# A change to a kernel

A Trainium2 kernel in raw Bass. Each change is traced through the code before it is run; then its result is given, and at the end why.

## The inputs

The reference program's inputs, by name, type and shape:

~~~text
L0_attn_x: float32 [4, 1024, 256]
L0_attn_Wq: float32 [256, 256]
L0_attn_Wk: float32 [256, 256]
L0_attn_Wv: float32 [256, 256]
L0_attn_Wf1: float32 [256, 32]
L0_attn_Wf2: float32 [32, 256]
L0_attn_Wbeta: float32 [256, 8]
L0_attn_Wog1: float32 [256, 32]
L0_attn_Wog2: float32 [32, 256]
L0_attn_norm_w: float32 [256]
L0_attn_Wo: float32 [256, 256]
L0_ffn_w1: float32 [8, 1024, 256]
L0_ffn_w2: float32 [8, 256, 512]
L0_ffn_router_w: float32 [8, 256]
~~~

## The kernel

This version passes the check below. Parts that the changes do not touch are left out, as marked.

~~~python
import numpy as np
from contextlib import ExitStack
import concourse.bass as bass
from concourse import mybir
F32 = mybir.dt.float32
I32 = mybir.dt.int32
U32 = mybir.dt.uint32
ALU = mybir.AluOpType
ACT = mybir.ActivationFunctionType
AX = mybir.AxisListType
P = 128
BATCH, SEQ, DIM = 4, 1024, 256
TOKENS = BATCH * SEQ
KCH = DIM // P
EXPERTS, INNER, TOPK = 8, 512, 2
TILES = TOKENS // P
ICH = INNER // P
LN_EPS = 1e-5
SLOTS = TOKENS * TOPK // P + EXPERTS - 1
PAIRS = SLOTS // 2
assert SLOTS == 2 * PAIRS + 1
SPARE_TILES = EXPERTS - 1
READY = 4
ROOM = TOKENS + P
XS_SPARE = EXPERTS * ROOM
XS_ROWS = XS_SPARE + SPARE_TILES * P
XW = DIM + 4
SUM_ROWS = TOKENS + (EXPERTS + SPARE_TILES) * P
GROUPS = 4
GT = TOKENS // P // GROUPS
HEADS, HD = 8, 32
HQ = P // HD
CHAINS = (HEADS // HQ) * BATCH
RANK = 32
EPS = 1e-6
CT = 16
SUB = 2 * CT
UN = 16
PT = CT * UN
PASSES = SEQ // PT
GS = CT + 1
LEVELS = (8, 4, 2, 1)
LW, RW = 16, 24
LOW, PAIR = 3, 2
FE = 12 * CT // 2
# ... lines 46 to 57 left out
        def _(sp):
            for x in runs[0::3]:
                sp.sem_clear(x)
        @block.scalar
        def _(act):
            for x in runs[1::3]:
                act.sem_clear(x)
        @block.vector
        def _(dve):
            for x in runs[2::3]:
                dve.sem_clear(x)
def ffn_constants():
# ... lines 70 to 73 left out
    e = np.arange(EXPERTS)
    row = np.concatenate([
        (e[None, :] < e[:, None]).ravel(),
        e, e * ROOM,
        np.arange(TOKENS // P) * P, np.arange(SLOTS),
# ... lines 79 to 84 stand in the diff
def refine(dve, link, root, var, tmp):
    link(dve.tensor_tensor(tmp[:, :], root[:, :], root[:, :], ALU.mult))
# ... lines 87 to 97 stand in the diff
            sb(n, [P, GT, EXPERTS]) for n in ("prob", "rank", "both", "slot", "pick"))
        self.tmax, self.tsum = sb("tmax", [P, GT]), sb("tsum", [P, GT])
        self.beats, self.ties = sb("beats", [P, GT * 64]), sb("ties", [P, GT * 64])
        self.sel, self.upto = sb("sel", [P, TOPK, GT, EXPERTS]), sb("upto", [P, EXPERTS, GT])
        self.slot_f, self.wtop = sb("slot_f", [P, TOPK, GT]), sb("wtop", [P, TOPK, GT])
        self.p_t, self.p_g, self.p_c = banks[0:2], banks[2:4], banks[4:6]
        (self.s_stat, self.s_var, self.s_ln, self.s_std, self.s_xn, self.s_tr, self.s_xt, self.s_gate, self.s_sub, self.s_exp,
         self.s_both, self.s_cnt, self.s_rows, self.s_own) = (
            sem("r_" + n) for n in "stat var ln std xn tr xt gate sub exp both cnt rows own".split())
# ... lines 107 to 114 left out
    def lasting(sb, cst):
        return {"lower": sb("lower", [P, P]), "ones": sb("ones", [P, P]), "row": sb("row", [P, cst["row"].shape[1]]),
                "part": sb("part", [P, 1 + GT]), "next": sb("next", [P, EXPERTS])}
# ... lines 118 to 192 left out
        before = r.p_c[0][:, 0:GT * EXPERTS].rearrange("p (i e) -> p i e", e=EXPERTS)
# ... lines 194 to 222 left out
    def gate_tensor(self, pe, g):
        r, b = self, g % len(self.rows)
        def gate(i):
# ... lines 226 to 243 left out
    def count_tensor(self, pe, g):
        r = self
        pe.wait_ge(r.s_both, g + 1)
        if g > 0:
            pe.wait_ge(r.s_rows, g)
# ... lines 249 to 269 stand in the diff
        cnt, ntile, tend, room = (tb(n, [P, EXPERTS]) for n in ("cnt", "ntile", "tend", "room"))
        done, tile_f = tb("done", [P, SLOTS, EXPERTS]), tb("tile_f", [P, SLOTS])
        def link(ins):
            r.link(dve, ins)
        dve.tensor_copy(t.tail[:, :], r.next[0:1, :]).then_inc(t.s_tail, 1)
# ... lines 275 to 282 left out
        link(dve.tensor_reduce(t.tab_f[:, :], done[:, :, :], AX.X, ALU.add))
        dve.tensor_scalar(t.tab_f[:, :], t.tab_f[:, :], float(EXPERTS - 1), None, ALU.min)
        link(dve.tensor_tensor(done[:, :, :], done[:, :, :], room[:, :].unsqueeze(1).to_broadcast(big), ALU.mult))
        link(dve.tensor_reduce(tile_f[:, :], done[:, :, :], AX.X, ALU.add))
        link(dve.tensor_tensor(tile_f[:, :], tile_f[:, :], r.COUNT, ALU.add))
# ... lines 288 to 301 stand in the diff
        def sb(name, shape, dt=F32, at=ctx):
            return at.enter_context(nc.sbuf_tensor(f"{tag}_{name}", shape, dt))
        def sem(name):
            sems.append(ctx.enter_context(nc.semaphore(f"{tag}_{name}")))
            return sems[-1]
        psum = [ctx.enter_context(nc.psum_tensor(f"{tag}_bank{i}", [P, 512], F32)) for i in range(8)]
        ident, rw = sb("ident", [P, P]), sb("rw", [P, KCH, EXPERTS])
        wts = Weights(sb, sem)
        table = Table(sb, sem)
        with ExitStack() as rctx:
            def rb(name, shape, dt=F32):
                return sb(name, shape, dt, rctx)
# ... lines 314 to 322 stand in the diff
                    for g in range(GROUPS):
                        for b in range(BATCH):
                            sp.dma_start(x[g][:, 2 * b:2 * b + 2, :], x_in[b * SEQ + g * PT:b * SEQ + (g + 1) * PT, :].rearrange("(i p) d -> p i d", p=P)).then_inc(s_x[g], 16)
                        if g == 0:
                            sp.dma_start(ident[:, :], a["ident"]).then_inc(s_cst, 16)
                            sp.dma_start(rw[:, :, :], a["rwt"]).then_inc(s_cst, 16)
                            Routing.load(sp, lasting, a, s_cst)
                    for g in range(GROUPS):
# ... lines 331 to 340 stand in the diff
                def _(dve):
                    dve.wait_ge(s_cst, 16 * 6)
                    r.link(dve, Routing.start(dve, lasting))
                    for g in range(GROUPS + 1):
                        if g < GROUPS:
                            dve.wait_ge(s_x[g], 16 * BATCH)
                            for i in range(GT):
                                r.stats_vector(dve, x[g], i)
                            r.moments_vector(dve, g)
                        if g > 0:
                            r.logits_vector(dve, g - 1)
                        if g < GROUPS:
                            r.norm_vector(dve, g, x[g])
                        if g > 0:
                            r.choose_vector(dve, g - 1)
                    table.vector(dve, r, rb)
                @block.scalar
                def _(act):
                    act.preload_act_table_set("natural_log_exp_and_others")
                    for g in range(GROUPS + 1):
                        if g < GROUPS:
                            r.std_scalar(act, g)
                        if g > 0:
                            r.choose_scalar(act, g - 1)
                        if g < GROUPS:
                            r.turn_scalar(act, g)
                @block.tensor
                def _(pe):
                    pe.wait_ge(s_cst, 16 * 6)
                    for g in range(GROUPS + 1):
                        if g > 0:
                            r.count_tensor(pe, g - 1)
                        if g < GROUPS:
# ... lines 374 to 386 stand in the diff
def ffn_second(nc, tag, a, table, x2, out, xs, pool_sems):
    with ExitStack() as ctx:
        sems = []
        def sb(name, shape, dt=F32, at=ctx):
            return at.enter_context(nc.sbuf_tensor(f"{tag}_{name}", shape, dt))
        def sem(name):
            sems.append(ctx.enter_context(nc.semaphore(f"{tag}_{name}")))
            return sems[-1]
        psum = [ctx.enter_context(nc.psum_tensor(f"{tag}_bank{i}", [P, 512], F32)) for i in range(8)]
        ident, s_copy = sb("ident", [P, P]), sem("copy")
        def copy_out(sp):
            for g in range(GROUPS):
                rows = slice(g * TOKENS // GROUPS, (g + 1) * TOKENS // GROUPS)
# ... lines 400 to 404 left out
class Weights:
    def __init__(self, sb, sem):
        self.w1, self.w2 = sb("w1", [P, EXPERTS * KCH * 2 * INNER]), sb("w2", [P, EXPERTS * ICH * DIM])
        self.s = sem("w")
    def load(self, sp, a, which):
        for e in which:
            if e > 0:
                sp.wait_ge(self.s, 32 * e)
            sp.dma_start(self.w1[:, e * 2048:(e + 1) * 2048].rearrange("p (k f) -> p k f", k=KCH), a["w1t"][e]).then_inc(self.s, 16)
            sp.dma_start(self.w2[:, e * 1024:(e + 1) * 1024].rearrange("p (k f) -> p k f", k=ICH), a["w2t"][e]).then_inc(self.s, 16)
def token_rows(t, first, count):
    return t[first:first + count * P, :].rearrange("(i p) d -> p i d", p=P)
# ... lines 417 to 439 stand in the diff
            def load(m, b):
                if not early(m):
                    sp.wait_ge(s_xT, m - 1)
                    sp.wait_ge(s_wt, m - 1)
                t = sp.value_load(table.tile[0:1, bass.ds(m, 1)], min_val=0, max_val=XS_SPARE // P + SPARE_TILES - 1)
                sp.dma_start(rows[b][:, :], xs[bass.ds(t * P, P), :]).then_inc(s_in[b], 16)
            sp.dma_start(ident[:, :], a["ident"]).then_inc(s_id, 16)
# ... lines 447 to 464 left out
        def _(pe):
            def turn_rows(m, j, b):
                pe.wait_ge(s_in[b], 16 * j + 16)
                if not early(m):
                    pe.wait_ge(s_xTs, m - 1)
# ... lines 470 to 498 stand in the diff
            def expert(m):
                return pe.value_load(table.expert[0:1, bass.ds(m, 1)], min_val=0, max_val=EXPERTS - 1)
            def step(j, b, last=False):
                m = 2 * j + b
# ... lines 503 to 513 stand in the diff
            turn_rows(0, 0, 0)
            step(0, 0)
            step(0, 1)
            with pe.Fori(1, PAIRS) as j:
# ... lines 518 to 542 stand in the diff
                dve.wait_ge(s_in[b], 16 * j + 16)
                if not early(m):
                    dve.wait_ge(s_ys, m - 1)
                dve.tensor_tensor(first[b][:, :], rows[b][:, DIM + 3:DIM + 4], table.tab_f[:, bass.ds(m, 1)], ALU.is_equal).then_inc(s_first, 1)
                dve.tensor_copy(place_f[b][:, :], rows[b][:, DIM:DIM + 1]).then_inc(s_place, 1)
                dve.wait_ge(s_first, m + 1)
                dve.scalar_tensor_tensor(out=weight[b][:, :], in0=first[b][:, :], scalar=rows[b][:, DIM + 1:DIM + 2], in1=rows[b][:, DIM + 2:DIM + 3],
                                         op0=ALU.mult, op1=ALU.add).then_inc(s_wt, 1)
            def weigh(m, j, b):
                dve.wait_ge(s_y, m + 1)
# ... lines 553 to 556 left out
                dve.wait_ge(s_wt, m + 1)
                dve.tensor_scalar(yout[b][:, :], p_y[b], weight[b][:, 0:1], None, ALU.mult).then_inc(s_ys, 1)
# ... lines 559 to 573 stand in the diff
            for b in range(2):
                step(2 + b, 1, b)
            with dve.Fori(2, PAIRS) as j:
# ... lines 577 to 581 left out
        def _(pool):
            def step(m, j, b):
                pool.wait_ge(s_ys, m + 1)
                if not (isinstance(m, int) and m == 0):
                    pool.wait_ge(s_out[1 - b], 16 * j if b == 0 else 16 * j + 16)
                pool.sem_inc(s_go, 1)
                pool.indirect_dma_start(total, bass.IndirectOffsetOnAxis(ap=place[b][:, 0:1], axis=0), yout[b][:, :], None,
                                        compute_op=ALU.add).then_inc(s_out[b], 16)
            for b in range(2):
                step(b, 0, b)
            with pool.Fori(1, PAIRS) as j:
                for b in range(2):
                    step(2 * j + b, j, b)
            step(SLOTS - 1, PAIRS, 0)
            for b in range(2):
                pool.wait_ge(s_out[b], 16 * (PAIRS + 1 - b))
def attn_constants():
    c = {}
    p = np.arange(P)
    c["headsum"] = (p[:, None] // HD == p[None, :] // HD).astype(np.float32)
    hc = np.zeros((P, HD), np.float32)
    hc[p, p // HD] = 1.0
    c["headcol"] = hc
    sel = np.zeros((HEADS, 2, P), np.float32)
# ... lines 606 to 611 stand in the diff
    with ExitStack() as ctx:
        def last(name, shape, dt=F32):
            return ctx.enter_context(nc.sbuf_tensor(f"at_{name}", shape, dt))
        kept = []
        psum = [ctx.enter_context(nc.psum_tensor(f"at_bank{i}", [P, 512], F32)) for i in range(2)]
        wide = ctx.enter_context(nc.psum_tensor("at_wide", [P, 1024], F32))
        psum += [wide[:, 0:512], wide[:, 512:1024]]
        psum += [ctx.enter_context(nc.psum_tensor(f"at_bank{i}", [P, 512], F32)) for i in range(4, 8)]
        wq, wk, wv, wo = (last(n, [P, KCH, DIM]) for n in ("wq", "wk", "wv", "wo"))
        nw, rw = last("nw", [P, KCH]), last("rw", [P, KCH, EXPERTS])
        wcat = last("wcat", [P, KCH, FG])
        wrank = last("wrank", [P, DIM])
        ident, headsum, headcol = last("ident", [P, P]), last("headsum", [P, P]), last("headcol", [P, HD])
        epsk, eps4 = last("epsk", [P, 1]), last("eps4", [P, 1])
        mask = last("mask", [P, UN * GS])
        lasting = Routing.lasting(last, cst)
        k, v, gt = (last(n, [P, CHAINS, PT]) for n in ("k", "v", "gt"))
        qb = last("qb", [P, 2, CHAINS, PT])
        kb, q = qb[:, 0, :, :], qb[:, 1, :, :]
# ... lines 631 to 636 stand in the diff
        for n in ("w", "init", "stat", "in0", "in1"):
            kept.append(ctx.enter_context(nc.semaphore(f"at_{n}")))
        s_w, s_init, s_stat, *s_x = kept
        begin = ctx.enter_context(ExitStack())
        first_rows = {n: begin.enter_context(nc.sbuf_tensor(f"begin_{n}", [P, BATCH * PT // P, DIM], F32)) for n in ("xa", "ya")}
        first_rows["stats"] = begin.enter_context(nc.sbuf_tensor("begin_stats", [P, BATCH * PT // P, 6], F32))
        with nc.Block() as block:
            @block.sync
            def _(sp):
                for b in range(BATCH):
                    sp.dma_start(first_rows["xa"][:, 2 * b:2 * b + 2, :], token_rows(x1, b * SEQ, PT // P)).then_inc(s_x[b // 2], 16)
                for dst, src in ((wq, "wq"), (wk, "wk"), (wv, "wv"), (wo, "wo"), (wcat, "wcat"), (rw, "rwt")):
                    sp.dma_start(dst[:, :, :], w[src]).then_inc(s_w, 16)
                sp.dma_start(wrank[0:RANK, :], w["wf2"]).then_inc(s_w, 16)
                sp.dma_start(wrank[RANK:2 * RANK, :], w["wog2"]).then_inc(s_w, 16)
                sp.dma_start(wrank[2 * RANK:FG, :], cst["negsel"]).then_inc(s_w, 16)
                sp.dma_start(nw[:, :], w["nw"]).then_inc(s_w, 16)
# ... lines 654 to 659 stand in the diff
                dve.memset(eps4[:, :], 4 * EPS)
                dve.memset(mask[:, :], 1.0).then_inc(s_init, 1)
# ... lines 662 to 673 stand in the diff
        env = locals()
        def emission(tag):
            scope, sems = ExitStack(), []
            def sb(name, shape, dt=F32, at=scope):
                return at.enter_context(nc.sbuf_tensor(f"{tag}_{name}", shape, dt))
            def sem(name):
                sems.append(scope.enter_context(nc.semaphore(f"{tag}_{name}")))
# ... lines 681 to 703 stand in the diff
                    between(nc, sb, sem, psum, s, nxt, env, b, routing)
                clear(nc, sems)
        scope, sb, sem, sems = emission("begin")
        with scope:
            between(nc, sb, sem, psum, None, 0, env, {"o": None, "xr": None, **first_rows}, routing)
# ... lines 709 to 717 left out
def between(nc, sb, sem, psum, prev, nxt, env, z, routing):
    (x2, xs, wq, wk, wo, wcat, wrank, ident, headsum, epsk, eps4, k, q, kb, gt, xT, fg, lf, table, pool_sems) = (
        env[n] for n in ("x2 xs wq wk wo wcat wrank ident headsum epsk eps4 k q kb gt xT fg lf table pool_sems").split())
    o, xr, xa, ya, stats = (z[n] for n in ("o", "xr", "xa", "ya", "stats"))
    ends, begins = prev is not None, nxt is not None
    NT = BATCH * PT // P
    JOBS = [(t, w, g, c) for t, w in ((k, wk), (q, wq)) for g, c in QUARTERS]
    SQUARES = [psum[i] for i in (3, 2, 0, 1)]
    def rows(t, n, b, first=0):
        return t[bass.ds(first + b * SEQ + n * PT, PT), :].rearrange("(i p) d -> p i d", p=P)
    with ExitStack() as scope:
        def tb(name, shape, dt=F32):
            return sb(name, shape, dt, at=scope)
# ... lines 731 to 734 left out
        s_st = sem("st")
# ... lines 736 to 738 left out
        s_y, s_sqy, s_ssy, s_ly, s_ry, s_yn, s_wo, s_out = (sem("y" + n) for n in ("y", "sq", "ss", "l", "r", "n", "wo", "out"))
        s_f, s_a, s_e, s_l, s_lf, s_zero = (sem(n) for n in ("f", "a", "e", "l", "lf", "lz"))
        s_sq, s_ss, s_n1, s_n2, s_kn, s_bb, s_kb = (sem(n) for n in ("sq", "ss", "n1", "n2", "kn", "bb", "kb"))
# ... lines 742 to 749 stand in the diff
                stores = 0
                if ends:
                    for b in range(BATCH):
                        sp.wait_ge(s_out, 2 * b + 2)
# ... lines 754 to 760 stand in the diff
            @block.gpsimd
            def _(pool):
                if ends:
                    for j, (g, c) in enumerate(QUARTERS):
                        pool.wait_ge(s_y, j + 1)
                        if j >= 2:
                            pool.wait_ge(s_ssy, j - 1)
                        pool.tensor_tensor(sqy[j % 2][:, :], both(o, g, c), both(o, g, c), ALU.mult).then_inc(s_sqy, 1)
                if begins:
                    for j, (g, c) in enumerate(QUARTERS):
                        pool.wait_ge(s_ev, j + 1)
# ... lines 772 to 783 stand in the diff
                    t, w, g, c = JOBS[j]
                    if j >= 3:
                        pe.wait_ge(s_ev, j - 2)
                    for kc in range(KCH):
# ... lines 788 to 801 left out
                if ends:
                    pe.wait_ge(s_yn, 4)
                    for i in range(NT):
                        b, half = i // 2, i % 2
# ... lines 806 to 916 left out
            def _(dve):
# ... lines 918 to 967 left out
                if begins:
                    dve.wait_ge(s_bt, 1)
                    dve.tensor_scalar(fg[2 * RANK:FG, :], fg[2 * RANK:FG, :], 1.0, None, ALU.add).then_inc(s_beta, 1)
                    for j, (g, c) in enumerate(QUARTERS):
                        dve.wait_ge(s_n2, j + 1)
                        dve.tensor_tensor(both(k, g, c), both(k, g, c), rn[j % 2][:, :], ALU.mult).then_inc(s_kn, 1)
                        dve.wait_ge(s_kn, j + 1)
                        dve.wait_ge(s_bb, j + 1)
# ... lines 976 to 982 stand in the diff
    with ExitStack() as outer:
        a_sb = sb("a_sb", [P, CHAINS * UN, PAIR * RW], at=outer)
        a_top = sb("a_top", [P, CHAINS * UN, RW], at=outer)
        s_tk, s_tst = sem("tk"), [sem(f"tst{i}") for i in range(2)]
        fsum = [sb(f"fsum{i}", [P, UN // 4 * FE], at=outer) for i in range(2)]
        tk = sb("tk", [P, HQ, FE], at=outer)
        def chain(n):
            return n // 2 + HALVES * (n % 2)
        def regroup(sp, n):
            c = chain(n)
            sp.wait_ge(s_tst[n % 2], 16 * 4 * (n // 2 + 1))
            sp.dma_start(tk[c * UN:(c + 1) * UN, :, :], f_scr[c].rearrange("h (u x) -> u h x", u=UN)).then_inc(s_tk, 16)
        with ExitStack() as scope:
            def tb(name, shape):
                return sb(name, shape, at=scope)
# ... lines 998 to 1014 left out
            s_A, s_At, s_ts, s_go = sem("A"), sem("At"), sem("ts"), sem("ago")
# ... lines 1016 to 1034 left out
            with nc.Block() as block:
# ... lines 1036 to 1221 left out
                def _(sp):
                    for n in range(CHAINS):
                        if n > 0:
                            regroup(sp, n - 1)
                        sp.wait_ge(s_tse, n + 1)
# ... lines 1227 to 1236 stand in the diff
    ng, tm = tb("ng", [P, HQ * HS]), tb("tm", [P, HQ * HS])
    aq = tb("aq", [P, CT, HQ, SUB])
    zz, pr = tb("zz", [P, HQ * CT * CT]), tb("pr", [P, 3, HQ * CT * CT])
    s_zero, s_one, s_tp, s_ev, s_fine = sem("zero"), sem("one"), sem("tp"), sem("gev"), sem("fine")
# ... lines 1241 to 1243 left out
    KEYS, GROUPS = 4 * LOW, 6 * LOW
# ... lines 1245 to 1271 left out
        return bass.AP(tensor=tk, offset=first, ap=[[HQ * FE, P]] + inner)
    def inverse(eng):
        n = [0]
        def step(ins):
            n[0] += 1
            ins.then_inc(s_inv, 1)
            if n[0] > 1:
                eng.wait_ge(s_inv, n[0] - 1)
        for size, m in enumerate(SIZES):
# ... lines 1281 to 1309 left out
            def xmult(kk):
                rows = m - kk
                out = blk(tm, m, m, 0, m) if kk == 0 else pv[kk % 3][:, :, 0:rows, :]
                return eng.tensor_tensor(out, blk(tm, m + kk, rows, m + kk, m, di=0), z[:, :, kk:kk + 1, :].to_broadcast([P, blocks, rows, m]), ALU.mult)
            def xadd(kk):
                rows = m - kk
                out = blk(tm, m + kk, rows, 0, m)
                return eng.tensor_tensor(out, out, pv[kk % 3][:, :, 0:rows, :], ALU.add)
            product(zmult, zadd)
            product(xmult, xadd)
        assert n[0] == STEPS
    with nc.Block() as block:
# ... lines 1322 to 1330 stand in the diff
                if n >= 8:
                    pe.wait_ge(s_ev, n - 7)
                for cc in range(4):
                    t = pe.transpose(psum[n % 8][:, cc * P:(cc + 1) * P], column(n, cc), ident[:, :])
                t.then_inc(s_tp, 1)
            for n in range(12):
                if n == 0:
                    pe.wait_ge(s_ev, GROUPS)
# ... lines 1339 to 1358 left out
                for cc in range(4):
                    src = aq[:, 4 * n + cc, :, :] if n < 4 else tc[:, 4 * (n - 4) + cc, :, :]
# ... lines 1361 to 1363 left out
        def _(act):
            def zeros(shape):
                return bass.AP(tensor=mask, offset=0, ap=[[UN * GS, P]] + [[0, n] for n in shape])
# ... lines 1367 to 1379 left out
            for n in range(GROUPS):
# ... lines 1381 to 1384 left out
                bank = psum[n % 8][:, :].rearrange("p (c h l i) -> p h c l i", c=4, h=HQ, l=2)
                parts = [(slice(0, P), level - 1)] if level > 0 else [(slice(0, P // 2), 0), (slice(P // 2, P), 1)]
                for cc, cnt, isq, row0, i0, l0, width in runs(n):
                    for part, l in parts:
                        src = bank[part, :, cc:cc + cnt, l, l0:l0 + width]
# ... lines 1390 to 1417 left out
        def _(dve):
            dve.memset(tm[:, :].rearrange("p (h j s) -> p h j s", h=HQ, s=SUB + 1)[:, :, :, 0:1], 1.0).then_inc(s_one, 1)
            dve.wait_ge(s_tk, 16 * CHAINS)
            dst = bass.AP(tensor=tm, offset=SUB, ap=[[HQ * HS, P], [4 * (SUB + 1), HQ * CT // 2], [2 * (SUB + 1), 2]])
            dve.tensor_copy(dst, sums(0, [[12, HQ * CT // 2], [1, 2]])).then_inc(s_diag, 1)
            dst = bass.AP(tensor=ng, offset=2 * SUB, ap=[[HQ * HS, P], [4 * (SUB + 1), HQ * CT // 2], [SUB, 2], [1, 2]])
            dve.tensor_copy(dst, sums(6, [[12, HQ * CT // 2], [2, 2], [1, 2]])).then_inc(s_fine, 1)
            dve.wait_ge(s_one, 1)
            dve.wait_ge(s_diag, 1)
            inverse(dve)
def scan(nc, sb, sem, psum, s, env, z, nxt):
    k, q, kb, v, eg, ek, ta, S = (env[n] for n in "k q kb v eg ek ta S".split())
    o, xa, stats, s_pre, s_nxt = (z[n] for n in ("o", "xa", "stats", "pre", "nxt"))
    NT = BATCH * PT // P
# ... lines 1432 to 1434 left out
    with ExitStack() as scope:
        def tb(name, shape):
            return sb(name, shape, at=scope)
# ... lines 1438 to 1443 left out
        R, U, D, dS = ([tb(f"{n}{i}", [P, HC, HD]) for i in range(2)] for n in ("R", "U", "D", "dS"))
        b_p = [psum[f][:, 0:HC * RO].rearrange("p (c x) -> p c x", c=HC) for f in range(2)]
        b_u = [psum[2 + f][:, 0:HC * HD] for f in range(2)]
        s_pad, s_go = sem("pad"), sem("go")
        s_kq, s_kd, s_kr, s_ta, s_vi = sem("kq"), sem("kd"), sem("kr"), sem("ta"), sem("vi")
# ... lines 1449 to 1458 stand in the diff
                sp.wait_ge(s_pre, 16 * BATCH)
            @block.gpsimd
            def _(pool):
# ... lines 1462 to 1521 left out
            def _(act):
                for f in range(2):
                    act.sem_inc(s_O[f], 1)
                def stage(u, b, first):
                    if not first:
                        act.wait_ge(s_d[1], u - 1)
                    row = ta[:, bass.ds(u, 1), :, :].rearrange("p a c j -> p (a c) j")
                    act.copy(tu[b][:, :, :], row[:, :, 0:SUB])
                    act.copy(ar[b][:, :, 0:CT], row[:, :, SUB:KQ]).then_inc(s_ta, 1)
                def step(u, b, first, last):
                    for f in range(2):
                        act.wait_ge(s_u[f], u + 1)
                        if not (isinstance(u, int) and u == 0):
                            act.wait_ge(s_d[f], u)
                        act.copy(U[f][:, :, :].rearrange("p c v -> p (c v)"), b_u[f]).then_inc(s_U[f], 1)
                    for f in range(2):
                        act.wait_ge(s_dS[f], u + 1)
                        act.copy(o[:, HC * f:HC * f + HC, bass.ds(u * CT, CT)], b_p[f][:, :, SUB:KQ]).then_inc(s_O[f], 1)
                    if not last:
                        stage(u + 2, b, False)
# ... lines 1542 to 1551 left out
            def _(dve):
# ... lines 1553 to 1555 left out
                def step(u, b, last, row=None):
# ... lines 1557 to 1572 left out
                    for f in range(2):
# ... lines 1574 to 1578 left out
                        dve.tensor_tensor(S[:, ch, :], D[f][:, :, :], dS[f][:, :, :], ALU.add).then_inc(s_S[f], 1)
# ... lines 1580 to 1585 left out
                with dve.Fori(1, STAT // 2) as j:
                    for b in range(2):
                        step(2 * j + b, b, False)
                if nxt is not None:
                    dve.wait_ge(s_nxt, 16 * BATCH)
# ... lines 1591 to 1599 stand in the diff
                    dve.wait_ge(s_stat, NT)
def pool_dma_semaphores(nc, ctx, tag):
    return {n: ctx.enter_context(nc.semaphore(f"{tag}_{n}")) for n in ("scat", "out0", "out1")}
def macaron(nc, a, x, out):
    def scratch(name, shape):
        return nc.dram_tensor(name, shape, F32, kind="Internal").ap()
# ... lines 1606 to 1612 stand in the diff
        table = Table(sb, lambda n: ctx.enter_context(nc.semaphore(f"table_{n}")))
        attn(nc, x1, x2, xs, a, scratch("f", [CHAINS, HQ, UN * FE]), table, pool_sems[1])
        ffn_second(nc, "ffn2", a, table, x2, out, xs, pool_sems[1])
# ... lines 1616 to 1642 left out
~~~

## The check

Each version is built for the chip and then run in the instruction-level simulator with its race detector on. The run must end, and the outputs must be finite and agree with the reference within bounds. A version can fail by a data race, a semaphore race, a deadlock, NaN or inf, wrong values, a read of memory that it has not written, or a refusal by the build. The simulator fills memory that was never written with NaN and refuses most reads of bytes that still belong to an earlier tile.

## Change 1, to the kernel above

~~~diff
--- before.py
+++ after.py
@@ -79,6 +79,10 @@
     ]).astype(np.float32)
     c["row"] = np.repeat(row[None, :], P, 0)
     p = np.arange(P, dtype=np.float32)[:, None]
+    empty = np.zeros((EXPERTS + SPARE_TILES, P, XW), np.float32)
+    empty[:, :, DIM] = TOKENS + np.arange((EXPERTS + SPARE_TILES) * P).reshape(-1, P)
+    empty[:, :, XW - 1] = -1.0
+    c["empty"] = empty
     i = np.arange(GT, dtype=np.float32)[None, :]
     c["part"] = np.concatenate([p, p + SEQ * (i // (GT // BATCH)) + P * (i % (GT // BATCH))], 1).astype(np.float32)
     return c
@@ -87,11 +91,10 @@
     link(dve.scalar_tensor_tensor(out=tmp[:, :], in0=tmp[:, :], scalar=-0.5, in1=var[:, :], op0=ALU.mult, op1=ALU.mult))
     link(dve.scalar_tensor_tensor(out=root[:, :], in0=tmp[:, :], scalar=1.5, in1=root[:, :], op0=ALU.add, op1=ALU.mult))
 class Routing:
-    def __init__(self, lasting, sb, sem, banks, rw, ident, buffers):
+    def __init__(self, lasting, sb, sem, banks, rw, ident, rows, slot_u):
         self.rw, self.ident = rw, ident
         self.lower, self.ones, self.row, self.part, self.next = (lasting[n] for n in ("lower", "ones", "row", "part", "next"))
-        self.rows = [sb(f"rows{i}", [P, GT, XW]) for i in range(buffers)]
-        self.slot_u = [sb(f"slot_u{i}", [P, TOPK, GT], U32) for i in range(buffers)]
+        self.rows, self.slot_u = rows, slot_u
         self.stats, self.xt = sb("stats", [P, GT, 6]), [sb(f"xt{i}", [P, KCH, P]) for i in range(2)]
         self.mean, self.var, self.rstd, self.dm = (sb(n, [P, GT]) for n in ("mean", "var", "rstd", "dm"))
         self.prob, self.rank, self.both, self.slot, self.pick = (
@@ -249,21 +252,16 @@
         flat = r.both[:, :, :].rearrange("p i e -> p (i e)")
         pe.matmul(r.p_c[0][:, 0:GT * EXPERTS], r.lower[:, :], flat, start=True, stop=True).then_inc(r.s_cnt, 1)
         pe.matmul(r.p_c[1][:, 0:GT * EXPERTS], r.ones[:, :], flat, start=True, stop=True).then_inc(r.s_cnt, 1)
-    def scatter(self, pool, b, i, c, xs, s_scat):
-        pool.indirect_dma_start(xs, bass.IndirectOffsetOnAxis(ap=self.slot_u[b][:, c, i:i + 1], axis=0),
-                                self.rows[b][:, i, :], None).then_inc(s_scat, 16)
+def scatter(pool, rows, slot_u, xs, s_scat):
+    for i in range(GT):
+        for c in range(TOPK):
+            pool.indirect_dma_start(xs, bass.IndirectOffsetOnAxis(ap=slot_u[:, c, i:i + 1], axis=0), rows[:, i, :], None).then_inc(s_scat, 16)
 class Table:
     def __init__(self, sb, sem):
         self.tab_f = sb("tab_f", [P, SLOTS])
         self.expert, self.tile = sb("tab_e", [1, SLOTS], I32), sb("tab_t", [1, SLOTS], I32)
         self.tail = sb("tail", [1, EXPERTS], I32)
-        self.s_tab, self.s_tail, self.s_zero = sem("t_tab"), sem("t_tail"), sem("t_zero")
-    def empty(self, pool, rows, part):
-        pool.memset(rows[:, :, :], 0.0).then_inc(self.s_zero, 1)
-        pool.wait_ge(self.s_zero, 1)
-        for i in range(EXPERTS + SPARE_TILES):
-            pool.tensor_scalar(rows[:, i, DIM:DIM + 1], part, float(TOKENS + i * P), None, ALU.add)
-        pool.memset(rows[:, :, XW - 1:XW], -1.0).then_inc(self.s_zero, 1)
+        self.s_tab, self.s_tail = sem("t_tab"), sem("t_tail")
     def vector(self, dve, r, tb):
         t = self
         need = tb("need", [P, EXPERTS, TOKENS // P])
@@ -288,14 +286,13 @@
         dve.tensor_copy(t.expert[:, :], t.tab_f[0:1, :]).then_inc(t.s_tab, 1)
         dve.tensor_copy(t.tile[:, :], tile_f[0:1, :]).then_inc(t.s_tab, 1)
     def tails(self, sp, empty, xs, s):
-        sp.wait_ge(self.s_zero, 2)
         sp.wait_ge(self.s_tail, 1)
         for e in range(EXPERTS):
             row = sp.value_load(self.tail[0:1, e:e + 1], min_val=0, max_val=XS_SPARE - P)
-            sp.dma_start(xs[bass.ds(row, P), :], empty[:, e, :]).then_inc(s, 16)
+            sp.dma_start(xs[bass.ds(row, P), :], empty[e]).then_inc(s, 16)
 def spare_rows(eng, empty, xs, s):
     for m in range(SPARE_TILES):
-        eng.dma_start(xs[XS_SPARE + m * P:XS_SPARE + (m + 1) * P, :], empty[:, EXPERTS + m, :]).then_inc(s, 16)
+        eng.dma_start(xs[XS_SPARE + m * P:XS_SPARE + (m + 1) * P, :], empty[EXPERTS + m]).then_inc(s, 16)
 def ffn_first(nc, tag, x_in, x1, a, xs, pool_sems):
     with ExitStack() as ctx:
         sems = []
@@ -314,9 +311,9 @@
             s_cst, s_init, s_copy = sem("cst"), sem("init"), sem("copy")
             s_x = [sem(f"x{g}") for g in range(GROUPS)]
             x = [rb(f"x{i}", [P, GT, DIM]) for i in range(GROUPS)]
-            empty = rb("empty", [P, EXPERTS + SPARE_TILES, XW])
             lasting = Routing.lasting(rb, a)
-            r = Routing(lasting, rb, sem, psum, rw, ident, GROUPS)
+            r = Routing(lasting, rb, sem, psum, rw, ident, [rb(f"rows{i}", [P, GT, XW]) for i in range(GROUPS)],
+                        [rb(f"slot_u{i}", [P, TOPK, GT], U32) for i in range(GROUPS)])
             with nc.Block() as block:
                 @block.sync
                 def _(sp):
@@ -331,10 +328,9 @@
                         sp.wait_ge(s_x[g], 16 * BATCH)
                         for b in range(BATCH):
                             sp.dma_start(token_rows(x1, b * SEQ + g * PT, PT // P), x[g][:, 2 * b:2 * b + 2, :]).then_inc(s_copy, 16)
-                    sp.wait_ge(table.s_zero, 2)
-                    spare_rows(sp, empty, xs, s_init)
+                    spare_rows(sp, a["empty"], xs, s_init)
                     wts.load(sp, a, range(READY))
-                    table.tails(sp, empty, xs, s_init)
+                    table.tails(sp, a["empty"], xs, s_init)
                     sp.wait_ge(s_init, 16 * (SPARE_TILES + EXPERTS))
                     sp.wait_ge(s_copy, 16 * BATCH * GROUPS)
                 @block.vector
@@ -374,13 +370,9 @@
                             r.gate_tensor(pe, g)
                 @block.gpsimd
                 def _(pool):
-                    pool.wait_ge(s_cst, 16 * 6)
-                    table.empty(pool, empty, r.part[:, 0:1])
                     for g in range(GROUPS):
                         pool.wait_ge(r.s_rows, g + 1)
-                        for i in range(GT):
-                            for c in range(TOPK):
-                                r.scatter(pool, g, i, c, xs, pool_sems["scat"])
+                        scatter(pool, r.rows[g], r.slot_u[g], xs, pool_sems["scat"])
                     pool.wait_ge(pool_sems["scat"], 16 * TOPK * GT * GROUPS)
         experts(nc, ctx, sb, sem, psum, a, ident, table, wts, READY, xs, x1, pool_sems)
         clear(nc, sems)
@@ -417,23 +409,28 @@
 def experts(nc, ctx, sb, sem, psum, a, ident, table, wts, loaded, xs, total, pool_sems, finish=None):
     rows = [sb(f"tile{i}", [P, XW]) for i in range(2)]
     rowsT = [sb(f"tileT{i}", [P, KCH * P]) for i in range(2)]
-    gate = [sb(f"gate{i}", [P, INNER]) for i in range(2)]
-    actT = [sb(f"actT{i}", [P, ICH * P]) for i in range(2)]
+    inner = [sb(f"inner{i}", [P, ICH * P]) for i in range(2)]
     yout = [sb(f"yout{i}", [P, DIM]) for i in range(2)]
     place = [sb(f"place{i}", [P, 1], U32) for i in range(2)]
     first, weight, place_f = ([sb(f"{n}{i}", [P, 1]) for i in range(2)] for n in ("first", "weight", "place_f"))
     s_out = [pool_sems["out0"], pool_sems["out1"]]
     w1, w2 = wts.w1, wts.w2
+    half_now = [[sb(f"{n}{i}", [P, KCH, INNER]) for i in range(2)] for n in ("gate_now", "up_now")]
     p_x = [psum[0][:, 0:DIM], psum[1][:, 0:DIM]]
     p_g, p_u = [psum[2], psum[3]], [psum[4], psum[5]]
-    p_t = p_g
     p_y = [psum[6][:, 0:DIM], psum[7][:, 0:DIM]]
     s_in = [sem(f"in{i}") for i in range(2)]
     s_xT, s_xTs, s_first, s_place, s_wt = sem("xT"), sem("xTs"), sem("first"), sem("place"), sem("wt")
     s_g, s_u, s_silu, s_act = sem("g"), sem("u"), sem("silu"), sem("act")
-    s_aT, s_aTs, s_y, s_ys, s_go, s_id = sem("aT"), sem("aTs"), sem("y"), sem("ys"), sem("go"), sem("id")
+    s_now = [sem("gate_now"), sem("up_now")]
+    s_y, s_ys, s_go, s_id = sem("y"), sem("ys"), sem("go"), sem("id")
     def early(m):
         return isinstance(m, int) and m < 2
+    def fetch(eng, copy, m, b, half):
+        e = eng.value_load(table.expert[0:1, bass.ds(m, 1)], min_val=0, max_val=EXPERTS - 1)
+        eng.wait_ge(wts.s, e * 32 + 32)
+        src = w1[:, :].rearrange("p (e k s f) -> p e k s f", e=EXPERTS, k=KCH, s=2)[:, bass.ds(e, 1), :, half, :]
+        copy(half_now[half][b][:, :, :], src.rearrange("p e k f -> p (e k) f")).then_inc(s_now[half], 1)
     with nc.Block() as block:
         @block.sync
         def _(sp):
@@ -470,29 +467,25 @@
                 for k in range(KCH):
                     t = pe.transpose(p_x[b][:, k * P:(k + 1) * P], rows[b][:, k * P:(k + 1) * P], ident[:, :])
                 t.then_inc(s_xT, 1)
-            def up(m, b, e, half):
+            def up(m, b, half):
+                pe.wait_ge(s_now[half], m + 1)
                 if half == 0:
-                    pe.wait_ge(wts.s, e * 32 + 32)
                     pe.wait_ge(s_xTs, m + 1)
                     if not early(m):
-                        pe.wait_ge(s_aTs, m - 1)
+                        pe.wait_ge(s_act, m - 1)
                 bank = (p_g if half == 0 else p_u)[b]
-                for k in range(KCH):
-                    t = pe.matmul(bank[:, :], rowsT[b][:, k * P:(k + 1) * P],
-                                  w1[:, bass.ds(e * 2048 + (k * 1024 + half * INNER), INNER)],
-                                  start=(k == 0), stop=(k == KCH - 1))
+                for i in range(ICH):
+                    for k in range(KCH):
+                        t = pe.matmul(bank[:, i * P:(i + 1) * P],
+                                      half_now[half][b][:, k, i * P:(i + 1) * P],
+                                      rowsT[b][:, k * P:(k + 1) * P], start=(k == 0), stop=(k == KCH - 1))
                 t.then_inc(s_g if half == 0 else s_u, 1)
-            def turn_act(m, b):
+            def down(m, b, e):
                 pe.wait_ge(s_act, m + 1)
-                for k in range(ICH):
-                    t = pe.transpose(p_t[b][:, k * P:(k + 1) * P], gate[b][:, k * P:(k + 1) * P], ident[:, :])
-                t.then_inc(s_aT, 1)
-            def down(m, b, e):
-                pe.wait_ge(s_aTs, m + 1)
                 if not early(m):
                     pe.wait_ge(s_ys, m - 1)
                 for k in range(ICH):
-                    t = pe.matmul(p_y[b], actT[b][:, k * P:(k + 1) * P],
+                    t = pe.matmul(p_y[b], inner[b][:, k * P:(k + 1) * P],
                                   w2[:, bass.ds(e * 1024 + k * DIM, DIM)],
                                   start=(k == 0), stop=(k == ICH - 1))
                 t.then_inc(s_y, 1)
@@ -503,11 +496,8 @@
                 lead = isinstance(m, int) and m == 0
                 if not last:
                     turn_rows(m + 1, j + (b == 1), 1 - b)
-                e = expert(m)
-                up(m, b, e, 0)
-                if not lead:
-                    turn_act(m - 1, 1 - b)
-                up(m, b, e, 1)
+                up(m, b, 0)
+                up(m, b, 1)
                 if not lead:
                     down(m - 1, 1 - b, expert(m - 1))
             pe.wait_ge(s_id, 16)
@@ -518,25 +508,27 @@
                 step(j, 0)
                 step(j, 1)
             step(PAIRS, 0, last=True)
-            turn_act(SLOTS - 1, 0)
             down(SLOTS - 1, 0, expert(SLOTS - 1))
         @block.scalar
         def _(act):
-            def step(m, b):
+            def step(m, b, last=False):
                 act.wait_ge(s_xT, m + 1)
                 if not early(m):
                     act.wait_ge(s_u, m - 1)
                 act.copy(rowsT[b][:, :], p_x[b]).then_inc(s_xTs, 1)
                 act.wait_ge(s_g, m + 1)
                 if not early(m):
-                    act.wait_ge(s_aT, m - 1)
-                act.activation(gate[b][:, :], p_g[b][:, :], ACT.Silu).then_inc(s_silu, 1)
+                    act.wait_ge(s_y, m - 1)
+                act.activation(inner[b][:, :], p_g[b][:, :], ACT.Silu).then_inc(s_silu, 1)
+                if not last:
+                    fetch(act, act.copy, m + 1, 1 - b, 0)
+            fetch(act, act.copy, 0, 0, 0)
             for b in range(2):
                 step(b, b)
             with act.Fori(1, PAIRS) as j:
                 for b in range(2):
                     step(2 * j + b, b)
-            step(SLOTS - 1, 0)
+            step(SLOTS - 1, 0, last=True)
         @block.vector
         def _(dve):
             def meta(m, j, b):
@@ -559,15 +551,14 @@
             def step(m, j, b, last=False):
                 dve.wait_ge(s_silu, m + 1)
                 dve.wait_ge(s_u, m + 1)
-                dve.tensor_tensor(gate[b][:, :], gate[b][:, :], p_u[b][:, :], ALU.mult).then_inc(s_act, 1)
+                dve.tensor_tensor(inner[b][:, :], inner[b][:, :], p_u[b][:, :], ALU.mult).then_inc(s_act, 1)
+                if not last:
+                    fetch(dve, dve.tensor_copy, m + 1, 1 - b, 1)
                 if not (isinstance(m, int) and m == 0):
                     weigh(m - 1, j if b == 1 else j - 1, 1 - b)
                 if not last:
                     meta(m + 1, j + (b == 1), 1 - b)
-                dve.wait_ge(s_aT, m + 1)
-                if not early(m):
-                    dve.wait_ge(s_y, m - 1)
-                dve.tensor_copy(actT[b][:, :], p_t[b][:, :]).then_inc(s_aTs, 1)
+            fetch(dve, dve.tensor_copy, 0, 0, 1)
             meta(0, 0, 0)
             for b in range(2):
                 step(b, 0, b)
@@ -606,6 +597,8 @@
     for g in range(2):
         sel[g * HQ + p // HD, g, p] = -1.0
     c["negsel"] = sel.reshape(HEADS, 2 * P)
+    n = np.arange(TOPK * GT).reshape(1, TOPK, GT)
+    c["unused"] = (XS_ROWS + n * P + p[:, None, None]).astype(np.uint32)
     return c
 def attn(nc, x1, x2, xs, w, f_scr, table, pool_sems):
     cst = w
@@ -631,6 +624,7 @@
         eg, ek = last("eg", [P, CHAINS, UN * GS]), last("ek", [P, CHAINS, UN * GS])
         lf = ek
         fg = last("fg", [FG, BATCH * PT])
+        kept_rows, kept_slots = last("kept_rows", [P, GT, XW]), last("kept_slots", [P, TOPK, GT], U32)
         xT = gt[:, :, :].rearrange("p (k c) t -> p k (c t)", k=KCH)
         S = last("S", [P, CHAINS, HD])
         ta = last("ta", [P, UN, CHAINS, SUB + CT])
@@ -654,6 +648,7 @@
                 for dst, src in ((ident, "ident"), (headsum, "headsum"), (headcol, "headcol")):
                     sp.dma_start(dst[:, :], cst[src]).then_inc(s_w, 16)
                 Routing.load(sp, lasting, cst, s_w)
+                sp.dma_start(kept_slots[:, :, :], cst["unused"]).then_inc(s_w, 16)
             @block.vector
             def _(dve):
                 dve.memset(epsk[:, :], EPS)
@@ -662,12 +657,13 @@
                 dve.wait_ge(s_init, 1)
                 dve.memset(mask[:, :].rearrange("p (u s) -> p u s", s=GS)[:, :, 0:1], 0.0)
                 dve.memset(S[:, :, :], 0.0)
+                dve.memset(kept_rows[:, :, :], 0.0)
                 xa, stats = first_rows["xa"], first_rows["stats"]
                 for h in range(2):
                     dve.wait_ge(s_x[h], 16 * BATCH // 2)
                     for i in range(h * BATCH * PT // P // 2, (h + 1) * BATCH * PT // P // 2):
                         dve.bn_stats(stats[:, i, :], xa[:, i, :]).then_inc(s_stat, 1)
-                dve.wait_ge(s_w, 16 * 17)
+                dve.wait_ge(s_w, 16 * 18)
                 for c in range(KCH):
                     dve.tensor_scalar(wo[:, c, :], wo[:, c, :], nw[:, c:c + 1], None, ALU.mult)
                 Routing.start(dve, lasting)
@@ -681,23 +677,21 @@
                 return sems[-1]
             return scope, sb, sem, sems
         def routing(sb, sem, banks):
-            return Routing(lasting, sb, sem, banks, rw, ident, 1)
-        def fetched(sb, sem, begins):
+            return Routing(lasting, sb, sem, banks, rw, ident, [kept_rows], [kept_slots])
+        def fetched(sem):
             b = dict.fromkeys(("o", "xr", "xa", "ya", "stats"))
-            if begins:
-                b["xa"] = sb("xa", [P, BATCH * PT // P, DIM])
             b.update({n: sem(n) for n in ("pre", "nxt")})
             return b
         def rows(sb, z, b, begins):
             b["o"], b["xr"] = sb("o", [P, CHAINS, PT], at=z), sb("xr", [P, BATCH * PT // P, DIM], at=z)
             if begins:
-                b["ya"] = sb("ya", [P, BATCH * PT // P, DIM], at=z)
+                b["xa"], b["ya"] = (sb(n, [P, BATCH * PT // P, DIM], at=z) for n in ("xa", "ya"))
                 b["stats"] = sb("stats", [P, BATCH * PT // P, 6], at=z)
         def one(tag, s, nxt):
             scope, sb, sem, sems = emission(tag)
             with scope:
-                b = fetched(sb, sem, nxt is not None)
-                decays_and_triangles(nc, sb, sem, psum, s, env, b, nxt)
+                b = fetched(sem)
+                decays_and_triangles(nc, sb, sem, psum, s, env)
                 with ExitStack() as z:
                     rows(sb, z, b, nxt is not None)
                     scan(nc, sb, sem, psum, s, env, b, nxt)
@@ -742,8 +736,6 @@
         r = None
         if ends:
             r = routing(lambda n, sh, dt=F32: sb("r_" + n, sh, dt, at=scope), sem, [psum[0], psum[1]] + [psum[3][:, i * P:(i + 1) * P] for i in range(4)])
-            if not begins:
-                empty = tb("empty", [P, EXPERTS + SPARE_TILES, XW])
         with nc.Block() as block:
             @block.sync
             def _(sp):
@@ -754,7 +746,7 @@
                         sp.dma_start(rows(x2, prev, b), xr[:, 2 * b:2 * b + 2, :]).then_inc(s_st, 16)
                         stores += 16
                 if not begins:
-                    table.tails(sp, empty, xs, s_st)
+                    table.tails(sp, env["cst"]["empty"], xs, s_st)
                     stores += 16 * EXPERTS
                 if stores:
                     sp.wait_ge(s_st, stores)
@@ -772,12 +764,9 @@
                         pool.tensor_tensor(sqk[j][:, :], both(k, g, c), both(k, g, c), ALU.mult).then_inc(s_sq, 1)
                 if ends:
                     if not begins:
-                        table.empty(pool, empty, r.part[:, 0:1])
-                    pool.wait_ge(r.s_rows, 1)
-                    for i in range(GT):
-                        for c in range(TOPK):
-                            r.scatter(pool, 0, i, c, xs, pool_sems["scat"])
-                    pool.wait_ge(pool_sems["scat"], (prev + 1) * (16 * TOPK * GT))
+                        pool.wait_ge(r.s_rows, 1)
+                        scatter(pool, r.rows[0], r.slot_u[0], xs, pool_sems["scat"])
+                        pool.wait_ge(pool_sems["scat"], (PASSES + 1) * (16 * TOPK * GT))
             @block.tensor
             def _(pe):
                 def job(j):
@@ -976,7 +965,7 @@
                         dve.tensor_tensor(both(kb, g, c), both(k, g, c), psum[4 + j][:, :], ALU.mult).then_inc(s_kb, 1)
                 if ends and not begins:
                     table.vector(dve, r, tb)
-def decays_and_triangles(nc, sb, sem, psum, s, env, z, nxt):
+def decays_and_triangles(nc, sb, sem, psum, s, env):
     (k, q, kb, qb, lf, eg, ek, mask, headcol, f_scr) = (
         env[n] for n in "k q kb qb lf eg ek mask headcol f_scr".split())
     HALVES = CHAINS // 2
@@ -1227,10 +1216,10 @@
                         for x in range(4):
                             sp.dma_start(f_scr[chain(n), :, x * UN // 4 * FE:(x + 1) * UN // 4 * FE],
                                          fsum[n % 2][x * HD:x * HD + HQ, :]).then_inc(s_tst[n % 2], 16)
-        invert(nc, outer, sb, sem, psum, s, env, a_sb, a_top, tk, s_tk, regroup, z, nxt)
+        invert(nc, outer, sb, sem, psum, s, env, a_sb, a_top, tk, s_tk, regroup)
 def pass_rows(t, n, b, first=0):
     return t[bass.ds(first + b * SEQ + n * PT, PT), :].rearrange("(i p) d -> p i d", p=P)
-def invert(nc, scope, sb, sem, psum, s, env, a_sb, a_top, tk, s_tk, regroup, z, nxt):
+def invert(nc, scope, sb, sem, psum, s, env, a_sb, a_top, tk, s_tk, regroup):
     ident, ta, mask, xT, fg, wv, wrank, v, gt = (env[n] for n in "ident ta mask xT fg wv wrank v gt".split())
     def tb(name, shape):
         return sb(name, shape, at=scope)
@@ -1322,9 +1311,10 @@
         @block.sync
         def _(sp):
             regroup(sp, CHAINS - 1)
-            if nxt is not None:
-                for b in range(BATCH):
-                    sp.dma_start(z["xa"][:, 2 * b:2 * b + 2, :], pass_rows(env["x1"], nxt, b)).then_inc(z["nxt"], 16)
+        @block.gpsimd
+        def _(pool):
+            scatter(pool, env["kept_rows"], env["kept_slots"], env["xs"], env["pool_sems"]["scat"])
+            pool.wait_ge(env["pool_sems"]["scat"], (s + 1) * (16 * TOPK * GT))
         @block.tensor
         def _(pe):
             for n in range(GROUPS):
@@ -1449,10 +1439,13 @@
         s_r, s_u, s_d, s_Rt, s_R, s_dec, s_dS, s_S, s_U, s_O = ([sem(f"{n}{f}") for f in range(2)] for n in
             ("r", "u", "d", "Rts", "Rs", "dec", "dSs", "Ss", "Us", "Os"))
         s_stat = sem("nstat")
-        STAT = 4
+        STAT = 6
         with nc.Block() as block:
             @block.sync
             def _(sp):
+                if nxt is not None:
+                    for b in range(BATCH):
+                        sp.dma_start(xa[:, 2 * b:2 * b + 2, :], pass_rows(env["x1"], nxt, b)).then_inc(s_nxt, 16)
                 for b in range(BATCH):
                     sp.wait_ge(s_S[1], 2 * b + 5)
                     sp.dma_start(z["xr"][:, 2 * b:2 * b + 2, :], pass_rows(env["x1"], s, b)).then_inc(s_pre, 16)
@@ -1591,9 +1584,6 @@
                 with dve.Fori(STAT // 2, (STAT + NT) // 2) as j:
                     for b in range(2):
                         step(2 * j + b, b, False, 2 * j + b - STAT if nxt is not None else None)
-                with dve.Fori((STAT + NT) // 2, UN // 2 - 1) as j:
-                    for b in range(2):
-                        step(2 * j + b, b, False)
                 step(UN - 2, 0, False)
                 step(UN - 1, 1, True)
                 if nxt is not None:
@@ -1606,7 +1596,7 @@
     with ExitStack() as ctx:
         pool_sems = [pool_dma_semaphores(nc, ctx, tag) for tag in ("pool1", "pool2")]
         x1, x2 = scratch("x1", [SUM_ROWS, DIM]), scratch("x2", [SUM_ROWS, DIM])
-        xs = scratch("xs", [XS_ROWS, XW])
+        xs = scratch("xs", [XS_ROWS + TOPK * GT * P, XW])
         ffn_first(nc, "ffn1", x, x1, a, xs, pool_sems[0])
         def sb(name, shape, dt=F32):
             return ctx.enter_context(nc.sbuf_tensor(f"table_{name}", shape, dt))
~~~

### Trace

1. Hunks in order.
 - Constants: `c["empty"]` [15, 128, 260] joins the tables.
 - Routing: `rows` and `slot_u` are passed in. `scatter` becomes a function.
 - Table: `empty` and `s_zero` go. `tails` and `spare_rows` copy DRAM to DRAM.
 - ffn_first: the SBUF `empty` goes, along with the pool's `s_cst` wait.
 - experts: `gate`, `actT`, `p_t`, `s_aT` and `s_aTs` go. `inner`, `half_now` (4 x [P, 2, 512]), `s_now` and `fetch` come in, and `up` swaps its operands.
 - attn: `unused`, `kept_rows` and `kept_slots`; the wait goes from 17 to 18 loads.
 - `xa` moves into the scan scope, its load moves into scan, and STAT goes from 4 to 6.
 - Scatters move into `invert`, except the final one. `xs` gains 2048 rows.

2. `empty` contents. The removed code wrote `part + TOKENS + i*P` in column DIM, -1 in column XW-1, and 0 elsewhere. The new array holds TOKENS + i*128 + p, -1 and 0. `empty[e]` is [128, 260], like `xs[bass.ds(row, P), :]`. As an input it needs no `s_zero`. `tails` still waits `s_tail` before reading its register, and `tail` itself is unaltered.

3. ffn_first pool. Without `s_cst`, does a scatter read early? `pool.wait_ge(r.s_rows, g + 1)` still precedes each group, and the pool no longer reads `part`. It issues 16 DMAs x 4 groups, and the end waits for 16*2*8*4 = 1024. Closed.

4. `up` arithmetic. `half_now[half][b][:, k, i*P:(i+1)*P]` is stationary: 128 input features by 128 inner features. `rowsT` chunk k moves: 128 features by 128 tokens. The output is inner chunk i by tokens, in bank columns i*128.
 - `down` uses `inner[b][:, k*P:(k+1)*P]` as stationary, with inner on partitions, and w2 chunk k as moving. That is the layout `actT` had.
 - Four groups share each bank. Does the start of group i+1 harm group i? Group i has had both k matmuls by then. By the Trainium skill's page on PSUM, first_mm clears bits of the bank and leaves the data. Every group is closed before the next opens, so the sums stand.

5. `fetch` source. The old index was e*2048 + k*1024 + half*512. The view `(e k s f)` with 8, 2, 2, 512 has strides 2048, 1024, 512, 1. Merging a one-wide e with k gives stride 1024, so [P, 2, 512] matches the target. ACT and DVE each copy SBUF to SBUF with their own register, which is legal for both. `table.expert` was filled in an earlier block.

6. Ring of `half_now`. Can fetch(m+1) overwrite a buffer still read by up(m-1)?
 - ACT fetches after `s_g` >= m+1, so up(m, half 0) has finished. DVE fetches after `s_u` >= m+1.
 - The Trainium skill's TensorE page says matmuls start and complete in program order, so up(m-1) is done as well.
 - m=0: both fetches precede the loops. m=1: fetched inside step 0. m=35: fetched in step 34 into buffer 1. m=70: fetched in step 69 into buffer 0; the last step is told not to fetch. `SLOTS - 1` = 70, so no index reaches 71. DVE's closing call is left out, but its `step` had the `last` argument before.

7. Weights in flight. PE dropped `wait_ge(wts.s, ...)`, yet `down` reads w2. up(m) waits `s_now[0]` >= m+1, whose copy follows ACT's wait for e*32+32. That total needs both loads of e, and `load` issues e+1 only after 32*(e+1). down(m) follows on the same PE stream, so w2 is covered.

8. Other experts buffers.
 - `p_g[b]` and `p_u[b]`: up(m) waits `s_act` >= m-1, so DVE's multiply of m-2 is finished. That multiply read `p_u` after `s_silu`, which covers ACT's read of `p_g`.
 - `rowsT[b]`: ACT waits `s_u` >= m-1, hence both halves of m-2.
 - `inner[b]`: ACT waits `s_y` >= m-1, hence down(m-2), which itself followed `s_act`.
 - `yout` and `p_y` keep their `s_ys` wait. Nothing retained waits on `s_aT` or `s_aTs`.

9. Does a cycle form? In step m PE issues turn(m+1), up(m), down(m-1).
 - up(m, 1) needs DVE's fetch from step m-1, which needs only `s_u` >= m and weights.
 - down(m-1) needs `s_act` >= m, also from DVE step m-1.
 - DVE step m then needs up(m) and `s_silu`; ACT needs `s_y` >= m-1, from PE step m-1. Its weigh(m-1) needs down(m-1), which follows up(m) on PE.
 - Every wait points backwards. SP's remaining weight loads are in omitted lines, so their placement cannot be traced. The visible row loads need only meta(m-2) and turn(m-2).

10. Space. experts: -8 KiB for `gate` and `actT`, +4 KiB `inner`, +16 KiB `half_now`. Beside 96 KiB of weights and a few KiB of tiles this is far from 208 KiB. attn gains 8320 + 64 = 8384 bytes, while `xa` (8192) leaves the decays and invert scopes: net 192 there. The routing buffers leave `between`. Scan itself grows by 8384, but `a_sb` (24 KiB) and `a_top` (12 KiB) are closed by then. The full totals include omitted tiles and cannot be formed.

11. First contents of `kept_*`. `kept_rows` is memset on DVE and `kept_slots` is loaded with `unused`. Load count: 6 + 3 + 1 + 3 = 13, plus four Routing loads = 17, now 18; the wait is 16*18. The values run from XS_ROWS to XS_ROWS + 15*128 + 127 = XS_ROWS + 2047, inside the enlarged `xs`, and all distinct. No table tile reaches those rows, since `max_val` stops at XS_ROWS/128 - 1. The input's declared dtype is in omitted lines.

12. Deferred scatter, PASSES = 4. invert(0) scatters zeros to unused rows, reaching 256. between(0) fills `kept_*`; invert(1) scatters it, reaching 512. invert(2) and invert(3) reach 768 and 1024, carrying passes 1 and 2. The final `between` waits `s_rows` 1, scatters pass 3 and waits 5*256 = 1280. Each pass goes out once.
 - WAR: invert(s) waits for (s+1)*256, so between(s) cannot overwrite rows in flight.
 - RAW: in the non-final `between` the pool no longer waits `s_rows`. Does the next scatter see finished writes? They lie in separate Blocks. `table.tile` is likewise written by DVE with nothing waiting on its `s_tab` increment, yet is read by SP's `value_load` in a later block of the passing kernel, so the Block boundary has to order completed work. The dropped wait is closed by that.

13. `xa` in scan. SP issues four loads into the new `xa`, each adding 16 to `s_nxt`; DVE waits 64 before the statistics. Trips: `Fori(1, 3)` runs steps 2..5, `Fori(3, 7)` runs 6..13 with rows 0..7, then 14 and 15. The removed loop would have been `Fori(7, 7)`, empty. All sixteen steps run once, provided the omitted prologue is steps 0 and 1, as the old loop start implies. `between` runs within the same `z` scope, so `xa` is still held.

14. Balance. No fault was met on the printed lines. The riskiest new access is the fetch of slot m+1's weights into the buffer read by slot m-1; it is closed by `act.wait_ge(s_g, m + 1)` and `dve.wait_ge(s_u, m + 1)`. Next is the cross-block reuse of `kept_rows`, closed by the pool's full-count wait in `invert`. What remains uncertain is omitted space and input declarations. The forecast is a pass.

Verdict before the run: it passes the check (chance of passing: 83 in 100).

### Result

The version passed the check. It also gave the right result on a Trainium2 chip.

## Why change 1 passed

A near version failed with a semaphore race:

~~~text
SemaphoreRace: DVE (I-2387) waits for semaphore $149 at_w >= 272, which can be met by SP (I-2348) (incremented it to 16), SP (I-2349) (incremented it to 32), SP (I-2350) (incremented it to 48), SP (I-2351) (incremented it to 64), SP (I-2352) (incremented it to 80), SP (I-2353) (incremented it to 96), SP (I-2354) (incremented it to 112), SP (I-2355) (incremented it to 128), SP (I-2356) (incremented it to 144), SP (I-2357) (incremented it to 160), SP (I-2358) (incremented it to 176), SP (I-2359) (incremented it to 192), SP (I-2360) (incremented it to 208), SP (I-2361) (incremented it to 224), SP (I-2362) (incremented it to 240), SP (I-2363) (incremented it to 256), SP (I-2364) (incremented it  [cut]
~~~

From that version to this one:

~~~diff
--- before.py
+++ after.py
@@ -650,5 +650,4 @@
                 Routing.load(sp, lasting, cst, s_w)
                 sp.dma_start(kept_slots[:, :, :], cst["unused"]).then_inc(s_w, 16)
-                sp.wait_ge(s_w, 16 * 18)
             @block.vector
             def _(dve):
@@ -665,5 +664,5 @@
                     for i in range(h * BATCH * PT // P // 2, (h + 1) * BATCH * PT // P // 2):
                         dve.bn_stats(stats[:, i, :], xa[:, i, :]).then_inc(s_stat, 1)
-                dve.wait_ge(s_w, 16 * 17)
+                dve.wait_ge(s_w, 16 * 18)
                 for c in range(KCH):
                     dve.tensor_scalar(wo[:, c, :], wo[:, c, :], nw[:, c:c + 1], None, ALU.mult)
~~~

The place that could most easily have broken is the load count on `s_w` in `attn`. The change adds one transfer, `sp.dma_start(kept_slots[:, :, :], cst["unused"]).then_inc(s_w, 16)`. That makes 6 + 3 + 1 + 3 = 13 printed loads, 4 from `Routing.load` (six `s_cst` loads less `ident` and `rw`) and this one: 18, or 288. This version waits for all of them: `dve.wait_ge(s_w, 16 * 18)`.

The near version kept `dve.wait_ge(s_w, 16 * 17)` and put its wait for 288 on SP alone, which does not hold DVE back. Its message is about DVE waiting for 272 and lists SP increments that can meet it. With 18 loads in flight, 272 no longer means that the first 17 have landed; likely the new load can supply part of the count while `wo`, `nw` or a `Routing` constant is still arriving. DVE then scales `wo` and runs `Routing.start`. The message is cut and names no data pair.

The deciding rule is on the Trainium skill's DMA page: DMAs complete in no fixed order, and transfers sharing a semaphore can fill each other's count, so only the full total shows that all data landed. The message confirms it for the checker. A chip run of the near version: not run.

The trace in hindsight. The forecast was right. Step 11 decided it: 13 + 4 + 1 loads against "the wait is 16*18". It did not say why 17 would be unsafe, and step 14 ranked other accesses as riskiest.

Step 9 is false: DVE's fetch in step m-1 "needs only `s_u` >= m and weights". It also stands behind `dve.wait_ge(s_silu, m + 1)`, which there is `s_silu` >= m, and behind the preceding steps' `weigh` and `meta` waits. These point backwards too, so no cycle follows.

Step 12's ordering at the Block boundary was inferred from other uses, and step 13 assumed an omitted prologue. The pass settles, for the checker, the space, the dtype of `unused` and the placement of the remaining weight loads.

To carry over. When a change adds a DMA to a semaphore shared by several loads, recount every increment and check that each wait meant to cover them all asks for the new full total, because the added load can stand in for an unfinished one.
